# A change to a kernel

A Trainium2 kernel in raw Bass. Each change is traced through the code before it is run; then its result is given, and at the end why.

## The inputs

From the reference program:

~~~python
kernel_name = 'mk_xattn_ffn_d4_seqx_r8_915dc6'
~~~

The reference program's inputs, by name, type and shape:

~~~text
x: float32 [16, 128, 256]
ctx_2048: float32 [16, 128, 256]
mask_Bx1x2048_fk1: float32 [16, 1, 256]
L0_xattn_encoding: float32 [2, 1, 1, 256, 8]
L0_xattn_Wq: float32 [128, 128]
L0_xattn_bq: float32 [128]
L0_xattn_Wk: float32 [128, 128]
L0_xattn_bk: float32 [128]
L0_xattn_Wv: float32 [128, 128]
L0_xattn_bv: float32 [128]
L0_xattn_Wm: float32 [128, 128]
L0_xattn_bm: float32 [128]
L0_ffn_gate_w: float32 [32, 256]
L0_ffn_w1: float32 [32, 256, 176]
L0_ffn_w2: float32 [32, 176, 256]
L0_ffn_w3: float32 [32, 256, 176]
L0_ffn_sw1: float32 [256, 352]
L0_ffn_sw2: float32 [352, 256]
L0_ffn_sw3: float32 [256, 352]
L1_xattn_ln_w: float32 [256]
L1_xattn_ln_b: float32 [256]
L1_xattn_wq: float32 [2048, 256]
L1_xattn_wq_scale: float32 []
L1_xattn_q_in_scale: float32 [256]
L1_xattn_wqx: float32 [2048, 256]
L1_xattn_wqx_scale: float32 []
L1_xattn_qx_in_scale: float32 [256]
L1_xattn_wk: float32 [1024, 256]
L1_xattn_wk_scale: float32 []
L1_xattn_k_in_scale: float32 [256]
L1_xattn_wv: float32 [1024, 256]
L1_xattn_wv_scale: float32 []
L1_xattn_v_in_scale: float32 [256]
L1_xattn_w_kv_x: float32 [2048, 256]
L1_xattn_qln_w: float32 [128]
L1_xattn_qln_b: float32 [128]
L1_xattn_kln_w: float32 [128]
L1_xattn_kln_b: float32 [128]
L1_xattn_qxln_w: float32 [128]
L1_xattn_qxln_b: float32 [128]
L1_xattn_kxln_w: float32 [128]
L1_xattn_kxln_b: float32 [128]
L1_xattn_wproj: float32 [256, 4096]
L1_xattn_proj_w_scale: float32 []
L1_xattn_proj_in_scale: float32 []
L1_xattn_proj_smooth: float32 [4096]
L1_ffn_Wr: float32 [256, 8]
L1_ffn_Wg: float32 [8, 256, 256]
L1_ffn_Wu: float32 [8, 256, 256]
L1_ffn_Wd: float32 [8, 256, 256]
L2_ffn_w_gate: float32 [1024, 256]
L2_ffn_w_up: float32 [1024, 256]
L2_ffn_w_down: float32 [256, 1024]
L2_ffn_ln_weight: float32 [1024]
L3_xattn_Wq: float32 [128, 128]
L3_xattn_bq: float32 [128]
L3_xattn_Wk: float32 [128, 128]
L3_xattn_bk: float32 [128]
L3_xattn_Wv: float32 [128, 128]
L3_xattn_bv: float32 [128]
L3_ffn_w1: float32 [682, 256]
L3_ffn_w3: float32 [682, 256]
L3_ffn_w2: float32 [256, 682]
~~~

## The kernel

This version passes the check below. Parts that the changes do not touch are left out, as marked.

~~~python
from contextlib import ExitStack
import numpy as np
import concourse.bass as bass
from concourse import mybir
F32 = mybir.dt.float32
BF16 = mybir.dt.bfloat16
U16 = mybir.dt.uint16
U32 = mybir.dt.uint32
ALU = mybir.AluOpType
ACT = mybir.ActivationFunctionType
AX = mybir.AxisListType
P = 128
B = 16
D = 256
DC = D // P
BANK = 512
EPS = 1e-5
# ... lines 18 to 20 left out
N_EXP, TOP_K, CAP, INTER = 32, 6, 256, 176
SLOTS = N_EXP * CAP
# ... lines 23 to 28 left out
class Count:
    def __init__(self, sem, base, unit):
        self.sem, self.base, self.unit = sem, base, unit
    def at(self, n):
        return self.base + n * self.unit
class Signals:
    def __init__(self, nc, ctx):
        self.nc, self.ctx, self.shared, self.ends = nc, ctx, {}, {}
        self.taken = {}
    def begin(self):
        self.taken = {}
    def new(self, name):
        sem = self.ctx.enter_context(self.nc.semaphore(name))
        self.ends[sem] = 0
        return sem
    def claim(self, name, n, unit=1, own=False):
        if own:
            sem = self.new(name)
        else:
            words = name.split("_")
            kind = words[1] if words[1] in ("d", "p", "v", "a", "g") else words[0]
            pool, at = self.shared.setdefault(kind, []), self.taken.get(kind, 0)
            if at == len(pool):
                pool.append(self.new(f"{name}_{len(pool)}"))
            sem = pool[at]
            self.taken[kind] = at + 1
        c = Count(sem, self.ends[sem], unit)
        self.ends[sem] += n * unit
        return c
class Chain:
    def __init__(self, engine, sem):
        self.engine, self.sem, self.n = engine, sem, 0
    def mark(self, instruction):
        instruction.then_inc(self.sem, 1)
        self.n += 1
        return self.n
    def after(self, n=None):
        self.engine.wait_ge(self.sem, self.n if n is None else n)
class Core:
    def __init__(self, nc, ctx, A, out):
        self.nc, self.ctx, self.A, self.out = nc, ctx, A, out
        self.sig = Signals(nc, ctx)
        self.bank = [ctx.enter_context(nc.psum_tensor(f"bank{i}", [P, BANK], F32)) for i in range(8)]
        self.X = self.sb("X", [P, B, D])
# ... lines 73 to 85 left out
        self.stages = 0
        sem = lambda n: self.sig.claim(n, 0, own=True).sem
# ... lines 88 to 90 left out
    def sb(self, name, shape, dt=F32, ctx=None):
        return (ctx or self.ctx).enter_context(self.nc.sbuf_tensor(name, shape, dt))
# ... lines 93 to 106 left out
class Load(Stage):
    def __init__(self, k, whole=False):
        self.k, self.whole = k, whole
# ... lines 110 to 133 left out
class Store(Stage):
    def __init__(self, k):
        self.k = k
# ... lines 137 to 147 left out
    for hd in (8, 16):
# ... lines 149 to 161 left out
class TernaryWeights:
    PIECE = 768
    def __init__(self, k, names, width, count, least):
        self.k, self.names, self.width, self.count, self.least = k, names, width, count, least
        self.pieces = [(i, min(self.PIECE, width - i)) for i in range(0, width, self.PIECE)]
    def allocate(self, ctx):
        s = lambda name, shape, dt=F32: self.k.sb(f"{self.names[0]}_{name}", shape, dt, ctx)
        self.w = s("wf", [P, 3, self.width])
        self.w16 = s("w16", [P, 3, self.width], BF16)
        self.sums_, self.sum, self.m, self.inv = s("sums", [P, 3, len(self.pieces)]), s("sum", [P, 3]), s("m", [P, 3]), s("inv", [P, 3])
    def signals(self):
        claim = self.k.sig.claim
        self.d_w = claim("t_d_w", 3, 16)
        self.v_sum = claim("t_v_sum", 1)
        self.v_w16 = claim("t_v_w16", 1)
# ... lines 177 to 179 left out
    def sums(self, v):
# ... lines 181 to 188 left out
        v.tensor_reduce(self.sum[:, :], self.sums_[:, :, :], AX.X, ALU.add).then_inc(self.v_sum.sem, 1)
    def total(self, t, ps):
        t.wait_ge(self.v_sum.sem, self.v_sum.at(1))
# ... lines 192 to 212 left out
                    c.mark(x)
                yield
# ... lines 215 to 222 stand in the diff
        self.NS = self.heads // self.J
        self.ROWS, self.MROWS = 6 * hd, 9 * (layer == 3)
        self.scale = float(hd) ** -0.5
        self.NH = B * self.heads
        self.NST = 3 if layer != 2 else 6
        self.NV = 5 if layer != 2 else 9
        self.NB = 2 if layer != 2 else 4
        self.ctx = ExitStack()
        self.order()
# ... lines 232 to 268 left out
    def allocate(self):
        k, layer, heads = self.k, self.layer, self.heads
# ... lines 271 to 276 left out
        self.V1 = s("V1", [P, self.NV, 2, heads, 32])
# ... lines 278 to 285 left out
        self.cut = k.nc.dram_tensor(f"cut_{layer}", (B, 2, P, 6, D), BF16, kind="Internal").ap()
        self.o_out = k.nc.dram_tensor(f"o_{layer}", (B, heads, 32, D), F32, kind="Internal").ap()
        self.r_out = k.nc.dram_tensor(f"r_{layer}", (B, heads, D), F32, kind="Internal").ap()
# ... lines 289 to 301 left out
    def signals(self):
        claim, NH, layer = self.k.sig.claim, self.NH, self.layer
# ... lines 304 to 312 left out
        self.d_row = [claim(f"a_d_row{i}", NH // 16 * self.J, 16) for i in range(2)]
# ... lines 314 to 319 left out
        self.g_V = claim("a_g_V", 2 * self.NV)
# ... lines 321 to 330 left out
    def loads(self, b):
        i, J = b % self.NST, self.J
        loads = []
        for w, stack in enumerate((self.stack_q, self.stack_k)):
            rows = self.cut[b, w].rearrange("(s j d) c n -> j (d c) s n", j=J, d=self.hd)
# ... lines 336 to 342 left out
    def rows(self, h, more=0):
# ... lines 344 to 346 left out
        A, layer = self.k.A, self.layer
# ... lines 348 to 388 left out
    def rows_of_ones(self, sp):
        sp.wait_ge(self.v_one.sem, self.v_one.at(1))
        for i in range(self.NST):
            for j in range(self.J):
                row = 64 * j + self.ROWS + self.MROWS
                sp.dma_start(self.stack_k[row:row + self.NX, i, :, :],
                             self.one16[:, :].unsqueeze(1).to_broadcast([self.NX, self.NS, D])).then_inc(self.d_one.sem, 16)
    def load_ctx(self, sp, b):
# ... lines 397 to 403 left out
        sp.dma_start(dst, self.k.A["ctx"][:, b, :]).then_inc(self.d_ctx[i].sem, 16)
    def store_cut(self, sp, b):
# ... lines 406 to 409 left out
        sp.dma_start(self.cut[b, 0, :, 0:3, :], q[:, 0:1, :].to_broadcast([P, 3, D])).then_inc(d.sem, 16)
        sp.dma_start(self.cut[b, 1, :, 0:3, :], kk[:, :, :]).then_inc(d.sem, 16)
        sp.dma_start(self.cut[b, 0, :, 3:5, :], q[:, 1:2, :].to_broadcast([P, 2, D])).then_inc(d.sem, 16)
# ... lines 413 to 426 left out
    def load_share(self, sp, b):
# ... lines 428 to 431 left out
        rows = self.o_out[b][:, self.hd, :].rearrange("h (c w) -> h c w", c=P // self.heads)
        sp.dma_start(self.share[:, i, :], rows).then_inc(self.d_share[i].sem, 16)
# ... lines 434 to 437 left out
    def load_O(self, sp, b):
# ... lines 439 to 442 left out
        sp.dma_start(self.num[:, i, :], self.o_out[b][:, 0:self.hd, :]).then_inc(self.d_or[i].sem, 16)
        sp.dma_start(self.den[:, i, :], self.r_out[b].unsqueeze(1).to_broadcast([self.heads, self.hd, D])).then_inc(self.d_or[i].sem, 16)
# ... lines 445 to 456 left out
    def scores(self, t, h, w):
# ... lines 458 to 465 left out
        if second:
# ... lines 467 to 469 left out
            if w % 8 == 0:
                t.wait_ge(self.d_row[g % 2].sem, self.d_row[g % 2].at((g // 2 + 1) * self.J))
            if w >= 3:
                t.wait_ge(self.a_exp.sem, self.a_exp.at(w - 2))
        for n in range(2):
            if first:
                rows, slot = self.rows(h)
# ... lines 477 to 481 left out
            if second:
                rows, slot = self.rows(w, self.NX)
# ... lines 484 to 512 left out
    def side_matmuls(self, t, what, at):
        k, layer, i = self.k, self.layer, at % self.NB
        ps = self.side_bank(t, (what, at))
        if what == "T":
            self.ternary.total(t, ps).then_inc(self.p_m.sem, 1)
# ... lines 518 to 543 left out
    def dve(self, v):
# ... lines 545 to 547 left out
        for t in self.steps():
# ... lines 549 to 556 left out
            if t == 61 and self.ternary:
                self.ternary.means(v, self.filled(v, ("T", 0))).then_inc(self.v_m.sem, 1)
# ... lines 559 to 598 left out
        g, at = divmod(h, 8)
# ... lines 600 to 607 left out
    def side_vectors(self, v, t):
        k, layer, X, c = self.k, self.layer, self.k.X, self.k.dve
        at = self.starts(t, 0)
        if at is not None:
            gain = self.scale if layer == 2 else 1.0
# ... lines 613 to 618 stand in the diff
            c.after()
            v.tensor_scalar(m[:, 2:3], m[:, 1:2], EPS, gain ** -2, ALU.add, ALU.mult).then_inc(self.v_var.sem, 1)
        at = self.starts(t, 4)
# ... lines 622 to 627 left out
                v.wait_ge(self.p_m.sem, self.p_m.at(self.uses["X" if layer == 0 else "Q", at - self.NB] + 1))
            dst = self.QK[:, i, 0, :] if layer == 2 else self.xn[:, i, :]
            v.tensor_scalar(dst, X[:, at, :], m[:, 0:1], m[:, 3:4], ALU.subtract, ALU.mult).then_inc(self.v_x.sem, 1)
        for w, what, after in ((1, "C", 7), (0, "X", 10)):
# ... lines 632 to 640 left out
        at = self.starts(t, 9)
# ... lines 642 to 648 left out
        at = self.ended(t, self.VALUES + 14)
# ... lines 650 to 659 left out
        at = self.ended(t, self.SUM)
# ... lines 661 to 669 left out
        at = self.ended(t, self.SUM + 3)
# ... lines 671 to 694 left out
        for side, rows in enumerate(([(0, 0), (0, 0), (0, 0), (1, 0), (1, 0), (2, 0), None, None, None],
                                     [(0, 1), (1, 1), (2, 1), (0, 1), (1, 1), (0, 1), (0, 2), (1, 2), (2, 2)])):
# ... lines 697 to 704 left out
    def copy_maxima(self, a, g):
        a.wait_ge(self.p_m.sem, self.p_m.at(self.uses["N", g] + 1))
        if g >= 2:
            a.wait_ge(self.d_row[g % 2].sem, self.d_row[g % 2].at(g // 2 * self.J))
        a.copy(self.nm_T[:, g % 2, :], self.k.bank[7][0:8 * self.NX, 0:P].bitcast(BF16)).then_inc(self.a_nm.sem, 1)
    def store_maxima(self, a, g):
        b, first = divmod(8 * g, self.heads)
# ... lines 712 to 716 left out
        for j in range(self.J):
            row = 64 * j + self.ROWS + self.MROWS
            a.dma_start(self.stack_q[row:row + self.NX, b % self.NST, slots, :],
                        self.nm_T[j * n * self.NX:(j + 1) * n * self.NX, g % 2, :]).then_inc(self.d_row[g % 2].sem, 16)
# ... lines 721 to 728 stand in the diff
            a.copy(self.V1[:, i, :, :, 0:self.hd], ps[:, 0:D].rearrange("p (n h d) -> p n h d", n=2, h=self.heads)).then_inc(self.a_V.sem, 1)
            return
        for n in range(2):
            x = a.activation(self.V1[:, i, n, :, 0:self.hd], ps[:, n * P:(n + 1) * P].rearrange("p (h d) -> p h d", h=self.heads),
# ... lines 733 to 742 left out
    def first_part(self, a, b):
# ... lines 744 to 751 left out
        if b >= self.NB:
            a.wait_ge(self.d_cut[i].sem, self.d_cut[i].at(5 * (b // self.NB)))
# ... lines 754 to 764 stand in the diff
            at = self.starts(t, 0)
            if at is not None:
# ... lines 767 to 772 stand in the diff
                    g.wait_ge(self.v_m.sem, self.v_m.at(self.by_dve[what, at] + 1))
                    x, y = self.QK[:, at % self.NB, w, :], self.t1[:, at % self.NB, w, :]
# ... lines 775 to 785 left out
            at = self.ended(t, self.SUM + 2)
# ... lines 787 to 792 stand in the diff
        part = [self.nm_part[:, i, :, :, j, :] for j in range(self.NX)]
# ... lines 794 to 803 left out
class Combine:
    def __init__(self, k):
        self.k = k
    def allocate(self, ctx):
        self.slot = self.k.sb("slot", [P, B, TOP_K], U32, ctx)
        self.wts = self.k.sb("wts", [P, B, 8], F32, ctx)
    def signals(self):
        claim = self.k.sig.claim
        self.d_row = [claim(f"c_d_row{j}", B, 16, own=True) for j in range(TOP_K)]
        self.v_add = claim("c_v_add", B * TOP_K, own=True)
    def gather(self, g, rows, b, j):
        if b:
            g.wait_ge(self.v_add.sem, self.v_add.at(TOP_K * (b - 1) + j + 1))
        at = bass.IndirectOffsetOnAxis(ap=self.slot[:, b, j:j + 1], axis=0)
        g.indirect_dma_start(rows[:, j, :], None, self.k.obuf, at, bounds_check=SLOTS, oob_is_err=False).then_inc(self.d_row[j].sem, 16)
    def add(self, v, rows, b, j):
        X = self.k.X
        v.wait_ge(self.d_row[j].sem, self.d_row[j].at(b + 1))
        if j:
            v.wait_ge(self.v_add.sem, self.v_add.at(TOP_K * b + j))
        v.scalar_tensor_tensor(X[:, b, :], rows[:, j, :], self.wts[:, b, j:j + 1], X[:, b, :], ALU.mult, ALU.add).then_inc(self.v_add.sem, 1)
class Fp8Weights:
# ... lines 826 to 829 left out
    def __init__(self, k):
        self.k = k
        self.cuts = [(j, c_, col) for j, (name, at, width) in enumerate(self.PARTS)
                     for c_ in range(DC) for col in range(at, at + width, self.STG)]
    def allocate(self, ctx):
        s = lambda name, shape, dt=F32: self.k.sb(f"f_{name}", shape, dt, ctx)
        self.lnwb = s("lnwb", [P, 2, D])
        self.ins, self.rins = s("ins", [P, 4, DC]), s("rins", [P, 4, DC])
        self.hln = s("hln", [P, 8])
        self.ws, self.ws2, self.wins = s("ws", [P, 6]), s("ws2", [P, 6]), s("wins", [P, 4, DC])
        self.smooth, self.rsmooth = s("smooth", [P, 2 * HEADS1]), s("rsmooth", [P, 2 * HEADS1])
        self.w3 = s("w3", [P, 3, DC, self.NW], BF16)
        self.wkv, self.wmean = s("wkv", [P, DC, 2 * self.NK]), s("wmean", [P, DC, GROUPS1])
    def allocate_staging(self, ctx):
        s = lambda name, n: self.k.sb(f"f_{name}", [P, n, self.STG], F32, ctx)
        self.stage, self.rest = s("stage", 2), s("rest", 3)
        self.mean = self.k.sb("f_mean", [P, 2, self.STG // HD1], F32, ctx)
    def signals(self):
        claim, n = self.k.sig.claim, len(self.cuts)
        self.d_par, self.v_par = claim("f_d_par", 6, 16), claim("f_v_par", 1)
        self.d_kv = claim("f_d_kv", 1, 16)
        self.d_st = [claim(f"f_d_st{i}", n // 2, 16) for i in range(2)]
        self.a_scaled, self.v_centred, self.a_w0, self.v_rest, self.a_w1, self.v_w2 = (
            claim(f"f_{x}", n) for x in ("a_scaled", "v_centred", "a_w0", "v_rest", "a_w1", "v_w2"))
    def load_parameters(self, sp):
        A = self.k.A
# ... lines 856 to 859 left out
    def load(self, sp, n):
# ... lines 861 to 863 left out
        sp.dma_start(self.stage[:, n % 2, :], self.k.A["w_in"][:, c_, col:col + self.STG]).then_inc(self.d_st[n % 2].sem, 16)
# ... lines 865 to 881 left out
        for at in (0, 4):
# ... lines 883 to 895 left out
        a.activation(x, x, ACT.Copy, scale=self.wins[:, j, c_:c_ + 1]).then_inc(self.a_scaled.sem, 1)
# ... lines 897 to 925 left out
TILES = SLOTS // P
class MoeTop6(Stage):
    NG = 4
# ... lines 929 to 935 left out
    def __init__(self, k, combine, fp8):
        self.k, self.combine, self.fp8 = k, combine, fp8
        self.ctx = ExitStack()
    def allocate(self):
        k, NG = self.k, self.NG
# ... lines 941 to 944 left out
        with ExitStack() as c:
            s = lambda name, shape, dt=F32: k.sb(f"m_{name}", shape, dt, c)
# ... lines 947 to 950 left out
            self.ex, self.total = s("ex", [P, NG, N_EXP]), s("total", [P, N_EXP])
# ... lines 952 to 958 stand in the diff
            self.keep, self.where = s("keep", [P, NG, N_EXP]), s("where", [P, NG, N_EXP])
            self.slotf = s("slotf", [P, B, TOP_K])
# ... lines 961 to 963 left out
        with ExitStack() as c:
            s = lambda name, shape, dt=F32: k.sb(f"m_{name}", shape, dt, c)
# ... lines 966 to 969 left out
        self.rows_out = k.obuf[0:SLOTS, :].rearrange("(e s p) d -> e p s d", e=N_EXP, p=P)
        self.signals()
    def signals(self):
        claim, G = self.k.sig.claim, self.GROUPS
# ... lines 974 to 976 left out
        self.v_hot, self.p_who, self.v_who, self.v_token = claim("m_v_hot", G), claim("m_p_who", G + 1), claim("m_v_who", G), claim("m_v_token", 1)
# ... lines 978 to 987 left out
        self.d_oe = [claim(f"m_d_oe{r}", E // 2, 16) for r in range(2)]
# ... lines 989 to 993 left out
    def sp(self, sp):
        A = self.k.A
# ... lines 996 to 999 left out
        sp.dma_start(self.count[:, :], A["c_count"]).then_inc(self.d_par.sem, 16)
        sp.dma_start(self.lane[:, :], A["c_lane"]).then_inc(self.d_par.sem, 16)
# ... lines 1002 to 1096 left out
    def tokens(self, t, g):
        ps = self.k.bank[0]
        t.wait_ge(self.v_hot.sem, self.v_hot.at(g + 1))
# ... lines 1100 to 1160 left out
        for ps, at, w, done in ((pa[:, 0:CAP], 0, P, None), (pa[0:self.W13 - 2 * P, CAP:2 * CAP], 2 * P, self.W13 - 2 * P, self.p_ea),
                                (pb[:, 0:CAP], P, P, self.p_eb)):
# ... lines 1163 to 1178 left out
    def dve(self, v):
        k, c, X, G = self.k, self.k.dve, self.k.X, self.GROUPS
        for n in range(3):
            self.moments(v, n)
            if n:
                self.normalise(v, n - 1)
# ... lines 1185 to 1191 stand in the diff
        self.choose(v, 0)
        self.slots(v, 0)
# ... lines 1194 to 1241 left out
        at = slice(bs[0], bs[-1] + 1)
# ... lines 1243 to 1248 left out
    def spread(self, a, n):
        return a.unsqueeze(len(a.shape)).to_broadcast(list(a.shape) + [n])
    def weights(self, v, g):
        c, NG = self.k.dve, self.NG
# ... lines 1253 to 1258 left out
        v.tensor_tensor(e, lg, self.spread(ntop[:, sl, 0], N_EXP), ALU.subtract).then_inc(self.v_lg.sem, 1)
    def choose(self, v, g):
        c, NG = self.k.dve, self.NG
# ... lines 1262 to 1289 left out
    def slots(self, v, g):
        c, NG = self.k.dve, self.NG
        sl = slice(NG * g, NG * (g + 1))
        slot, hot = self.combine.slot, self.hot
# ... lines 1294 to 1301 left out
        c.mark(v.tensor_tensor(hot[:, :, :, :], hot[:, :, :, :], self.where[:, :, :].unsqueeze(2).to_broadcast([P, NG, TOP_K, N_EXP]),
                               ALU.mult))
        c.after()
        c.mark(v.tensor_reduce(self.slotf[:, sl, :], hot[:, :, :, :], AX.X, ALU.add))
        c.after()
        v.tensor_scalar(slot[:, sl, :], self.slotf[:, sl, :], float(SLOTS), None, ALU.add).then_inc(self.v_slot.sem, 1)
    def places(self, v, g):
# ... lines 1309 to 1314 stand in the diff
        c.mark(v.tensor_scalar(self.cut[:, 0, :, :], slot, 7, None, ALU.logical_shift_right))
        c.mark(v.tensor_scalar(self.cut[:, 1, :, :], slot, P - 1, None, ALU.bitwise_and))
# ... lines 1317 to 1334 stand in the diff
        v.wait_ge(self.p_who.sem, self.p_who.at(g + 1))
# ... lines 1336 to 1356 left out
        X, b = self.k.X, 4 * g + 2 * pair
# ... lines 1358 to 1370 left out
    def expert_copy(self, v, e):
        i = e % 2
        v.wait_ge(self.p_ed.sem, self.p_ed.at(e + 1))
        if e >= 2:
            v.wait_ge(self.d_oe[i].sem, self.d_oe[i].at(e // 2))
        v.tensor_copy(self.oe[:, i, :, :].rearrange("p s d -> p (s d)"), self.k.bank[4 + i][:, :]).then_inc(self.v_oe.sem, 1)
    def act(self, a):
# ... lines 1378 to 1404 left out
        for i in range(2):
            a.wait_ge(self.d_oe[i].sem, self.d_oe[i].at(N_EXP // 2))
# ... lines 1407 to 1433 left out
    def store(self, a, e):
        i = e % 2
        a.wait_ge(self.v_oe.sem, self.v_oe.at(e + 1))
        a.dma_start(self.rows_out[e], self.oe[:, i, :, :]).then_inc(self.d_oe[i].sem, 16)
    def pool(self, g):
# ... lines 1439 to 1445 left out
        for e in range(N_EXP):
# ... lines 1447 to 1449 left out
            for s_ in range(2):
# ... lines 1451 to 1466 stand in the diff
        self.xn, self.xnT = s("xn", [P, B, D]), s("xnT", [P, 2, DC, NG, P])
        self.wr, self.expert = s("wr", [P, DC, NE]), s("expert", [P, N_EXP])
        self.count, self.lane = s("count", [P, P]), s("lane", [P, 1])
# ... lines 1470 to 1480 stand in the diff
        self.in_tile, self.at_place = s("in_tile", [P, B, 2, 2, NT], BF16), s("at_place", [P, B, 2, P], BF16)
        self.who, self.listed, self.token = s("who", [2 * NT, P]), s("listed", [P, 2, NT]), s("token", [P, NT], U32)
        self.ownf, self.own = s("ownf", [1, NT]), s("own", [1, NT], mybir.dt.int32)
        self.stats, self.mv, self.rstd = s("stats", [P, B, 6]), s("mv", [P, B, 2]), s("rstd", [P, B])
# ... lines 1485 to 1509 stand in the diff
        sp.dma_start(self.expert[:, :], A["c_expert"]).then_inc(self.d_par.sem, 16)
        sp.dma_start(self.trif[:, :], A["c_tri"]).then_inc(self.d_par.sem, 16)
        sp.dma_start(self.count[:, :], A["c_count"]).then_inc(self.d_par.sem, 16)
        sp.dma_start(self.lane[:, :], A["c_lane"]).then_inc(self.d_par.sem, 16)
# ... lines 1514 to 1520 left out
        for j in range(self.NT):
            r = j % self.RO
            sp.wait_ge(self.v_oe.sem, self.v_oe.at(j + 1))
            sp.dma_start(self.rows_out[j * P:(j + 1) * P, :], self.oe[:, r, :]).then_inc(self.d_oe[r].sem, 16)
    def pe(self, t):
# ... lines 1526 to 1535 left out
        t.wait_ge(self.v_own.sem, self.v_own.at(1))
        own = {}
# ... lines 1538 to 1577 left out
    def totals(self, t):
        t.matmul(self.k.bank[6][:, 0:self.NE], self.ones16[:, :], self.before[:, B, :], start=True, stop=True).then_inc(self.p_all.sem, 1)
    def tokens(self, t):
        n, last = 2 * self.NT, 2 * B - 1
        t.wait_ge(self.v_hot.sem, self.v_hot.at(1))
# ... lines 1583 to 1589 left out
    def rows_T(self, t, j):
        ps = self.k.bank[j % 2]
        t.wait_ge(self.d_xe[j % self.RX].sem, self.d_xe[j % self.RX].at(j // self.RX + 1))
# ... lines 1593 to 1633 left out
    def dve(self, v):
# ... lines 1635 to 1649 left out
        for i in range(self.NT + 3):
            if 0 <= i - 1 < self.NT:
                self.product(v, i - 1)
            if i >= 3:
# ... lines 1654 to 1661 stand in the diff
        for b in bs:
            c.mark(v.bn_stats(self.stats[:, b, :], X[:, b, :]))
# ... lines 1664 to 1678 left out
        c, X = self.k.dve, self.k.X
# ... lines 1680 to 1686 left out
    def choose(self, v, g):
        c, NE, NG, top, pr = self.k.dve, self.NE, self.NG, self.top, self.pr
# ... lines 1689 to 1698 left out
        v.tensor_tensor(pr[:, 0, sl], top[:, sl, 1], top[:, sl, 0], ALU.subtract).then_inc(self.v_df.sem, 1)
# ... lines 1700 to 1723 left out
    def slots(self, v, g):
        c, NG, NE, sl = self.k.dve, self.NG, self.NE, slice(4 * g, 4 * g + 4)
# ... lines 1726 to 1730 left out
        v.tensor_copy(self.slot[:, sl, :], self.slotf[:, sl, :]).then_inc(self.v_slot.sem, 1)
# ... lines 1732 to 1738 left out
    def counting(self, *shape):
        n = self.count[:, 0:shape[-1]]
        for _ in shape[1:]:
            n = n.unsqueeze(1)
        return n.to_broadcast([P] + list(shape))
    def spread(self, a, n):
        return a.unsqueeze(len(a.shape)).to_broadcast(list(a.shape) + [n])
    def layout(self, v):
        c, NE, NT = self.k.dve, self.NE, self.NT
        n, before = self.tiles[:, 0, :], self.tiles[:, 1, :]
        v.wait_ge(self.p_all.sem, self.p_all.at(1))
        v.tensor_scalar(n, self.k.bank[6][:, 0:NE], (P - 1) / 2.0, 1.0 / P, ALU.add, ALU.mult).then_inc(self.v_all.sem, 1)
        v.wait_ge(self.v_all.sem, self.v_all.at(1))
# ... lines 1752 to 1758 left out
    def list_tokens(self, v):
        c, NT, tile = self.k.dve, self.NT, self.in_tile
# ... lines 1761 to 1770 left out
        v.tensor_scalar(tile[:, :, :, 0, :], tile[:, :, :, 0, :], self.lane[:, 0:1], None, ALU.mult).then_inc(self.v_hot.sem, 1)
        self.owners(v)
        v.wait_ge(self.p_who.sem, self.p_who.at(1))
        v.tensor_copy(self.who[:, :], self.k.bank[7][0:2 * NT, 0:P]).then_inc(self.v_who.sem, 1)
        v.wait_ge(self.p_list.sem, self.p_list.at(1))
        v.tensor_copy(self.listed[:, :, :].rearrange("p m n -> p (m n)"), self.k.bank[6][:, 0:2 * NT]).then_inc(self.v_list.sem, 1)
        v.wait_ge(self.v_list.sem, self.v_list.at(1))
        v.scalar_tensor_tensor(self.token[:, :], self.listed[:, 1, :], float(P), self.listed[:, 0, :], ALU.mult,
                               ALU.add).then_inc(self.v_token.sem, 1)
    def owners(self, v):
        c, NE, NT = self.k.dve, self.NE, self.NT
        c.mark(v.tensor_tensor(self.past[:, :, :], self.incl[0:1, 0:NE - 1].unsqueeze(1).to_broadcast([1, NT, NE - 1]),
                               self.count[0:1, 0:NT].unsqueeze(2).to_broadcast([1, NT, NE - 1]), ALU.is_le))
        c.after()
        c.mark(v.tensor_reduce(self.ownf[:, :], self.past[:, :, :], AX.X, ALU.add))
        c.after()
# ... lines 1787 to 1794 stand in the diff
        c.mark(v.reciprocal(pr[:, 2, :], pr[:, 0, :]))
        c.after()
        c.mark(v.tensor_tensor(pr[:, 3, :], pr[:, 1, :], pr[:, 2, :], ALU.mult))
# ... lines 1798 to 1807 left out
    def copy_out(self, v, j):
        r = j % self.RO
        v.wait_ge(self.p_dn.sem, self.p_dn.at(j + 1))
# ... lines 1811 to 1823 stand in the diff
                self.copy_T(a, g)
            if g >= 1:
                self.exp(a, g - 1)
        for i in range(self.NT + 2):
            if i < self.NT:
                self.copy_rows(a, i)
            if 0 <= i - 1 < self.NT:
# ... lines 1831 to 1841 left out
    def exp(self, a, g):
        sl = slice(self.NG * g, self.NG * (g + 1))
        a.wait_ge(self.v_df.sem, self.v_df.at(g + 1))
        a.activation(self.pr[:, 1, sl], self.pr[:, 0, sl], ACT.Exp).then_inc(self.a_df.sem, 1)
    def copy_rows(self, a, j):
        a.wait_ge(self.p_xT.sem, self.p_xT.at(j + 1))
        if j >= self.RT:
            a.wait_ge(self.p_up.sem, self.p_up.at(j - self.RT + 1))
        a.copy(self.xeT[:, j % self.RT, :, :].rearrange("p c t -> p (c t)"), self.k.bank[j % 2][:, 0:D]).then_inc(self.a_xT.sem, 1)
# ... lines 1851 to 1860 left out
    def pool(self, g):
# ... lines 1862 to 1867 left out
        for j in range(self.NT):
            r = j % self.RX
            if j >= self.RX:
                g.wait_ge(self.p_xT.sem, self.p_xT.at(j - self.RX + 1))
# ... lines 1872 to 1888 stand in the diff
        self.k, self.ternary = k, ternary
        self.ctx = ExitStack()
    def allocate(self):
        I = self.I
        s = lambda name, shape, dt=F32: self.k.sb(f"b_{name}", shape, dt, self.ctx)
        self.lnw = s("lnw", [P, I])
        self.wgate, self.wup = (self.ternary.w16[:, j, :].rearrange("p (c i) -> p c i", c=DC) for j in range(2))
        self.wdown = self.ternary.w16[:, 2, :].rearrange("p (c d) -> p c d", c=self.IC)
        self.stats, self.mv = s("stats", [P, B, 6]), s("mv", [P, B, 4])
        self.xn, self.xq, self.xqT = s("xn", [P, 2, D]), s("xq", [P, 2, D], BF16), s("xqT", [P, 3, D], BF16)
        self.sc = s("sc", [P, B, 12])
        self.sil, self.h, self.sq = s("sil", [P, 2, BANK]), s("h", [P, 4, I]), s("sq", [P, I])
        self.hq, self.hqT = s("hq", [P, 2, I], BF16), s("hqT", [P, 2, I], BF16)
        self.signals()
    def signals(self):
        claim = self.k.sig.claim
        self.d_par = claim("d_par", 1, 16)
        self.v_var, self.g_pow = claim("v_var", B), claim("g_rstd", B)
        self.v_rx, self.a_rx, self.v_xq, self.p_xT, self.a_xT = (claim(n, B) for n in ("b_v_rx", "b_a_rx", "b_v_xq", "p_tr", "a_T"))
        self.p_ua, self.p_ub, self.a_sil, self.v_h = (claim(n, 2 * B) for n in ("p_ua", "p_ub", "a_sg", "v_h"))
        self.a_sq, self.v_ms, self.g_ms = (claim(n, B) for n in ("b_a_sq", "b_v_ms", "b_g_ms"))
        self.v_rh, self.a_rh, self.v_hq, self.p_hT, self.a_hT = (claim(n, B) for n in ("b_v_rh", "b_a_rh", "b_v_hq", "b_p_hT", "b_a_hT"))
        self.p_dn, self.v_dn = claim("p_dn", B), claim("v_dn", B)
# ... lines 1912 to 1916 left out
    def pe(self, t):
        t.wait_ge(self.ternary.v_w16.sem, self.ternary.v_w16.at(1))
# ... lines 1919 to 1961 left out
        k, c, X, sc, wm = self.k, self.k.dve, self.k.X, self.sc, self.ternary.m
# ... lines 1963 to 2079 left out
class TernaryFfn(Stage):
    NG, HT = 4, HT3
    def __init__(self, k, ternary):
        self.k, self.ternary = k, ternary
        self.ctx = ExitStack()
    def allocate(self):
        HT = self.HT
        s = lambda name, shape, dt=F32: self.k.sb(f"t_{name}", shape, dt, self.ctx)
        w16 = self.ternary.w16
        self.w1, self.w3 = (w16[:, j, :].rearrange("p (c i) -> p c i", c=DC) for j in range(2))
        self.w2 = w16[:, 2, :].rearrange("p (c d) -> p c d", c=HT)
        self.stats, self.mv, self.rstd = s("stats", [P, B, 6]), s("mv", [P, B, 2]), s("rstd", [P, B])
        self.xn, self.xf, self.xr = s("xn", [P, B, D]), s("xf", [P, 2, DC, BANK]), s("xr", [P, DC, BANK])
        self.xs, self.gs = s("xs", [P, 2, 3, DC, BANK], BF16), s("gs", [P, 2, 3, HT, BANK], BF16)
        self.sg, self.gf, self.gr = s("sg", [P, 2, BANK]), s("gf", [P, 3, BANK]), s("gr", [P, 3, BANK])
        self.signals()
    def signals(self):
        claim, NG, HT = self.k.sig.claim, self.NG, self.HT
        self.v_var, self.g_rstd, self.v_n = claim("v_var", 1), claim("g_rstd", 1), claim("v_n", B)
        self.p_tr, self.a_T = claim("p_tr", B // 2), claim("a_T", B // 2)
        self.a_x0, self.v_x1, self.a_x1, self.v_x2 = (claim(n, NG) for n in ("t_a_x0", "t_v_x1", "t_a_x1", "t_v_x2"))
        self.p_ua, self.p_ub, self.a_sg, self.v_g = (claim(n, NG * HT) for n in ("p_ua", "p_ub", "a_sg", "v_h"))
        self.a_g0, self.v_g1, self.a_g1, self.v_g2 = (claim(n, NG * HT) for n in ("t_a_g0", "t_v_g1", "t_a_g1", "t_v_g2"))
        self.p_dn, self.v_dn = claim("p_dn", 2 * NG), claim("v_dn", 2 * NG)
# ... lines 2104 to 2107 left out
    def pe(self, t):
        self.transposes(t, 0, 0)
        self.transposes(t, 0, 1)
        t.wait_ge(self.ternary.v_w16.sem, self.ternary.v_w16.at(1))
# ... lines 2112 to 2151 left out
        c, X = self.k.dve, self.k.X
# ... lines 2153 to 2178 left out
        X, c = self.k.X, self.k.dve
# ... lines 2180 to 2211 left out
    def add(self, v, g, pair):
        X, b = self.k.X, 4 * g + 2 * pair
        x = X[:, b:b + 2, :].rearrange("p b d -> p (b d)")
        v.wait_ge(self.p_dn.sem, self.p_dn.at(2 * g + pair + 1))
        v.scalar_tensor_tensor(x, self.k.bank[4 + pair][:, :], self.ternary.m[:, 2:3], x, ALU.mult, ALU.add).then_inc(self.v_dn.sem, 1)
# ... lines 2217 to 2268 left out
class Fp8Attention(Stage):
# ... lines 2270 to 2279 left out
    def __init__(self, k, combine, fp8):
        self.k, self.combine, self.fp8 = k, combine, fp8
        self.ctx = ExitStack()
# ... lines 2283 to 2305 left out
    def kind(item):
# ... lines 2307 to 2321 left out
    def allocate(self):
# ... lines 2323 to 2333 left out
        self.rows = s("rows", [P, TOP_K, D])
# ... lines 2335 to 2338 left out
    def signals(self):
        claim, NU = self.k.sig.claim, self.NU
        count = {c: sum(self.kind(x) == c for x in self.items) for c in "NVO"}
        self.d_pj = claim("f_d_pj", 8, 16, own=True)
        self.d_ctx = [claim(f"a_d_ctx{i}", B // 2, 16) for i in range(2)]
        self.v_eps = claim("f_v_eps", 1)
        self.v_var, self.g_rstd, self.v_n = claim("v_var", 2 * B), claim("g_rstd", 2 * B), claim("v_n", B)
        self.v_zm, self.g_z, self.v_z = (claim(f"f_{n}", B) for n in ("v_zm", "g_z", "v_z"))
        self.p_turn, self.a_turn = claim("p_tr", len(self.turn_of)), claim("a_T", len(self.turn_of))
        self.p_pj = claim("p_ua", len(self.items))
        self.a_sq, self.v_hv, self.v_hn = claim("a_sg", count["N"]), claim("f_v_hv", count["N"]), claim("f_v_hn", count["N"])
        self.g_hr, self.a_V, self.v_out = claim("f_g_hr", count["N"]), claim("f_a_V", count["V"]), claim("v_dn", count["O"])
        self.p_S, self.v_max, self.a_exp, self.v_rs, self.g_P, self.p_o, self.a_cb, self.v_cm, self.g_c, self.v_cb = (
            claim(n, NU) for n in ("a_p_S", "a_v_max", "a_a_exp", "f_v_rs", "f_g_P", "a_p_O", "f_a_cb", "f_v_cm", "f_g_c", "f_v_cb"))
# ... lines 2353 to 2416 left out
        t.wait_ge(self.a_turn.sem, self.a_turn.at(self.turn_of["P", u] + 1))
# ... lines 2418 to 2562 left out
    def scale_heads(self, v, item):
# ... lines 2564 to 2570 left out
        v.tensor_tensor(by_head(self.raw[:, r, :]), by_head(self.bank_of[item][:, :]),
                        self.factors(item).unsqueeze(2).to_broadcast([P, self.HPB, HD1]), ALU.mult).then_inc(self.v_hn.sem, 1)
# ... lines 2573 to 2593 left out
        at = lambda x: x.rearrange("p (r n) -> p r n", r=3)
        v.tensor_tensor(at(self.cb[:, u % self.NCB, :]), at(self.cf[:, :]), steps, ALU.subtract).then_inc(self.v_cb.sem, 1)
    def add(self, v, item):
        X, b, n = self.k.X, item[0], self.by_kind[item]
        v.wait_ge(self.p_pj.sem, self.p_pj.at(self.index[item] + 1))
        if item[2]:
            v.wait_ge(self.v_out.sem, self.v_out.at(n))
        v.scalar_tensor_tensor(X[:, b, :], self.bank_of[item][:, 0:D], self.fp8.ws2[:, 5:6], X[:, b, :],
                               ALU.mult, ALU.add).then_inc(self.v_out.sem, 1)
# ... lines 2603 to 2640 left out
            a.wait_ge(self.p_turn.sem, self.p_turn.at(self.turn_of["P", u - 3] + 1))
# ... lines 2642 to 2718 left out
    def round_z(self, g, b):
        zb, zm, zq = self.z_flat(b)
        g.wait_ge(self.v_zm.sem, self.v_zm.at(b + 1))
        if b + 1 < B:
            g.wait_ge(self.combine.v_add.sem, self.combine.v_add.at(TOP_K * (b + 1) + 4))
# ... lines 2724 to 2730 left out
    def divide(self, g, u):
        pm = self.Pm[:, u % 3, :].rearrange("p (h t) -> p h t", h=self.HPB)
        g.wait_ge(self.v_rs.sem, self.v_rs.at(u + 1))
        g.tensor_tensor(pm, pm, self.rs[:, u % 3, :].unsqueeze(2).to_broadcast([P, self.HPB, P]), ALU.mult).then_inc(self.g_P.sem, 1)
# ... lines 2735 to 2738 left out
def program(nc, A, out, stages=range(8)):
    with ExitStack() as ctx:
        k = Core(nc, ctx, A, out)
        plan = [Load(k, 0 not in stages)]
        l2 = TernaryWeights(k, ("w_gate", "w_up", "w_down"), DC * I2, D * I2, EPS)
        l3 = TernaryWeights(k, ("w1_L3", "w3_L3", "w2_L3"), DC * HT3 * P, D * HID3, 0.0)
        def stage(s):
            k.sig.begin()
            s.allocate()
            s.ctx.close()
            plan.append(s)
        if 0 in stages:
            stage(Attention(k, 0, None))
        if 1 in stages:
            with ExitStack() as memory:
                combine, fp8 = Combine(k), Fp8Weights(k)
                combine.allocate(memory)
# ... lines 2756 to 2767 stand in the diff
                l3.allocate(memory)
                stage(Attention(k, 3, l3))
                stage(TernaryFfn(k, l3))
# ... lines 2771 to 2802 left out
def arrays_of(inp):
    a = {k: np.asarray(v) for k, v in inp.items()}
    rows = lambda x: np.ascontiguousarray(np.transpose(x, (1, 0, 2)))
# ... lines 2806 to 2868 left out
~~~

## The check

Each version is built for the chip and then run in the instruction-level simulator with its race detector on. The run must end, and the outputs must be finite and agree with the reference within bounds. A version can fail by a data race, a semaphore race, a deadlock, NaN or inf, wrong values, a read of memory that it has not written, or a refusal by the build. The simulator fills memory that was never written with NaN and refuses most reads of bytes that still belong to an earlier tile. The race detector takes semaphore waits and drains, with what follows from them, as order. Queue order serves between TensorE's matmuls and transposes, except in the row-tile case below; on another engine it does not order a compute instruction's write after an earlier compute instruction's read, whatever the distance. It also counts as data races, when nothing orders them, two engines on one PSUM bank and 32-partition quadrant, reads included; two matmuls from different row tiles of one tiling mode into one bank and quadrant; and two Pool instructions in which different Q7 cores both read or both write the same 16 partitions, the cores being counted from each operand's start partition. A wait on an engine's compute instruction covers its earlier compute instructions. Most reads of SBUF or PSUM bytes last written under another tensor's name are refused, padding included.

## Change 1, to the kernel above

~~~diff
--- before.py
+++ after.py
@@ -215,8 +215,8 @@
 class Attention(Stage):
     NX = 3
     LEAD, TURNED, EXP, VALUES, SUM = 40, 21, 22, 24, 53
-    def __init__(self, k, layer, ternary):
-        self.k, self.layer, self.ternary = k, layer, ternary
+    def __init__(self, k, layer, ternary, pairs=None):
+        self.k, self.layer, self.ternary, self.pairs = k, layer, ternary, pairs
         self.hd = hd = 16 if layer == 2 else 8
         self.heads = P // hd
         self.J = 2 if hd == 8 else 1
@@ -613,6 +613,8 @@
             st, m = self.stats[:, at, :], self.mv[:, at, :]
             if layer == 0 and at % 4 == 0:
                 v.wait_ge(k.d_x[at // 4].sem, k.d_x[at // 4].at(1))
+            if self.pairs:
+                self.pairs.add(v, at)
             c.mark(v.bn_stats(st, X[:, at, :]))
             c.after()
             c.mark(v.bn_aggr(m[:, 0:2], st))
@@ -721,8 +723,8 @@
     def copy_V(self, a, b):
         i, ps = b % self.NV, self.k.bank[7]
         a.wait_ge(self.p_m.sem, self.p_m.at(self.uses["V", b] + 1))
-        if b == 0:
-            a.wait_ge(self.g_V.sem, self.g_V.at(2 * self.NV))
+        if b < self.NV:
+            a.wait_ge(self.g_V.sem, self.g_V.at(2 * b + 2))
         if b >= self.NV:
             a.wait_ge(self.p_O.sem, self.p_O.at((b - self.NV + 1) * self.heads // 4))
         if self.layer != 3:
@@ -754,11 +756,10 @@
         a.copy(self.parts[:, i, :, 0, :], self.QK[:, i, :, :]).then_inc(self.a_p0.sem, 1)
     def pool(self, g):
         k, layer, c = self.k, self.layer, self.k.pool
-        for i in range(self.NV):
-            g.memset(self.V1[:, i, :, :, :], 0.0).then_inc(self.g_V.sem, 1)
-            g.wait_ge(self.g_V.sem, self.g_V.at(2 * i + 1))
-            g.memset(self.V1[:, i, :, :, self.hd:self.hd + 1], 1.0).then_inc(self.g_V.sem, 1)
         g.wait_ge(k.v_const.sem, k.v_const.at(3))
+        if self.pairs:
+            self.pairs.gather(g, 0)
+            self.pairs.gather(g, 1)
         for t in self.steps():
             if self.eighth(t, 1) is not None:
                 self.cut_maxima(g, self.eighth(t, 1))
@@ -767,6 +768,10 @@
                 m = self.mv[:, at, :]
                 g.wait_ge(self.v_var.sem, self.v_var.at(at + 1))
                 g.tensor_tensor(m[:, 3:4], m[:, 2:3], k.half_pow[:, 0:1], ALU.pow).then_inc(self.g_pow.sem, 1)
+                if at < self.NV:
+                    self.clear_V(g, at)
+                if self.pairs and at + 2 < B:
+                    self.pairs.gather(g, at + 2)
             for w, what, after in ((1, "C", 8), (0, "X", 11)):
                 at = self.starts(t, after)
                 if at is not None and layer == 0:
@@ -787,6 +792,10 @@
             if at is not None and layer != 0:
                 g.wait_ge(self.v_on.sem, self.v_on.at(at + 1))
                 g.tensor_tensor(k.X[:, at, :], k.X[:, at, :], self.On[:, at % self.NB, :], ALU.add).then_inc(self.g_X.sem, 1)
+    def clear_V(self, g, i):
+        g.memset(self.V1[:, i, :, :, :], 0.0).then_inc(self.g_V.sem, 1)
+        g.wait_ge(self.g_V.sem, self.g_V.at(2 * i + 1))
+        g.memset(self.V1[:, i, :, :, self.hd:self.hd + 1], 1.0).then_inc(self.g_V.sem, 1)
     def cut_maxima(self, g, n):
         i, c = n % 2, self.k.pool
         nm, rest = self.nm[:, i], self.nm_rest[:, :, :, :]
@@ -952,7 +961,7 @@
             self.topi, self.topf, self.ntop = s("topi", [P, B, 8], U32), s("topf", [P, B, 8]), s("ntop", [P, B, 2])
             self.hot = s("hot", [P, NG, TOP_K, N_EXP])
             self.hit = s("hit", [P, self.GROUPS + 1, 1 + NG, N_EXP], BF16)
-            self.count, self.count16, self.lane = s("count", [P, P]), s("count16", [P, P], BF16), s("lane", [P, 1])
+            self.count, self.lane = s("count", [P, P]), s("lane", [P, 1])
             self.cut, self.cutf = s("cut", [P, 2, NG, TOP_K], U32), s("cutf", [P, 2, NG, TOP_K])
             self.in_tile, self.at_place = s("in_tile", [P, NG, TOP_K, 2, TILES], BF16), s("at_place", [P, NG, TOP_K, P], BF16)
             self.who = s("who", [P, P])
@@ -1185,7 +1194,6 @@
         self.normalise(v, 2)
         v.wait_ge(self.d_par.sem, self.d_par.at(6))
         c.mark(v.tensor_copy(self.tri[:, :], self.trif[:, :]))
-        c.mark(v.tensor_copy(self.count16[:, :], self.count[:, :]))
         c.mark(v.memset(self.hit[:, 0, 0, :], 0.0))
         v.tensor_copy(self.ones16[:, :], k.ones[:, :]).then_inc(self.v_one.sem, 1)
         self.weights(v, 0)
@@ -1309,6 +1317,7 @@
         c, NG = self.k.dve, self.NG
         sl = slice(NG * g, NG * (g + 1))
         slot, tile = self.combine.slot[:, sl, :], self.in_tile
+        counting = lambda n: self.count[:, 0:n].unsqueeze(1).unsqueeze(1).to_broadcast([P, NG, TOP_K, n])
         v.wait_ge(self.v_slot.sem, self.v_slot.at(g + 1))
         if g:
             v.wait_ge(self.p_who.sem, self.p_who.at(g))
@@ -1317,18 +1326,13 @@
         c.after()
         c.mark(v.tensor_copy(self.cutf[:, :, :, :], self.cut[:, :, :, :]))
         c.after()
-        c.mark(v.tensor_tensor(tile[:, :, :, 0, :], self.count[:, 0:TILES].unsqueeze(1).unsqueeze(1).to_broadcast([P, NG, TOP_K, TILES]), self.spread(self.cutf[:, 0, :, :], TILES), ALU.is_equal))
+        c.mark(v.tensor_tensor(tile[:, :, :, 0, :], counting(TILES), self.spread(self.cutf[:, 0, :, :], TILES), ALU.is_equal))
         c.after()
         for i in range(NG):
             c.mark(v.tensor_scalar(tile[:, i, :, 1, :], tile[:, i, :, 0, :], float(NG * g + i), None, ALU.mult))
         c.after()
         c.mark(v.tensor_scalar(tile[:, :, :, 0, :], tile[:, :, :, 0, :], self.lane[:, 0:1], None, ALU.mult))
-        for n in range(NG * TOP_K):
-            i, j = divmod(n, TOP_K)
-            x = v.tensor_scalar(self.at_place[:, i, j, :], self.count16[:, :], self.cutf[:, 1, i, j:j + 1], None, ALU.is_equal)
-            if n < NG * TOP_K - 1:
-                c.mark(x)
-        x.then_inc(self.v_hot.sem, 1)
+        v.tensor_tensor(self.at_place[:, :, :, :], counting(P), self.spread(self.cutf[:, 1, :, :], P), ALU.is_equal).then_inc(self.v_hot.sem, 1)
         c.after()
     def gather_tokens(self, v, g):
         ps = self.k.bank[0][:, 0:P]
@@ -1451,16 +1455,49 @@
                 at = bass.IndirectOffsetOnAxis(ap=self.token[:, 2 * e + s_:2 * e + s_ + 1], axis=0)
                 g.indirect_dma_start(self.xe[:, r, s_, :], None, self.k.xbuf, at, bounds_check=B * P - 1,
                                      oob_is_err=False).then_inc(self.d_xe[r].sem, 16)
+class Pairs:
+    RO, RR = 4, 4
+    def __init__(self, k):
+        self.k = k
+        self.rows_out = k.nc.dram_tensor("top2_out", (MoeTop2.NT * P, D), F32, kind="Internal").ap()
+    def allocate(self, ctx):
+        s = lambda name, shape, dt=F32: self.k.sb(f"pair_{name}", shape, dt, ctx)
+        self.place, self.pr, self.rows = s("place", [P, B, 2], U32), s("pr", [P, 4, B]), s("rows", [P, self.RR, 2, D])
+        self.oe = self.rows[:, :, 0, :]
+    def signals(self):
+        claim, NT = self.k.sig.claim, MoeTop2.NT
+        self.n_oe = [-(-(NT - i) // self.RO) for i in range(self.RO)]
+        self.d_oe = [claim(f"pair_d_oe{i}", self.n_oe[i], 16, own=True) for i in range(self.RO)]
+        self.d_row = [claim(f"pair_d_row{i}", B // self.RR * 2, 16, own=True) for i in range(self.RR)]
+        self.v_sum = claim("pair_v_sum", B, own=True)
+    def gather(self, g, b):
+        r = b % self.RR
+        if b == 0:
+            for i in range(self.RO):
+                g.wait_ge(self.d_oe[i].sem, self.d_oe[i].at(self.n_oe[i]))
+        if b >= self.RR:
+            g.wait_ge(self.v_sum.sem, self.v_sum.at(b - self.RR + 1))
+        for j in range(2):
+            at = bass.IndirectOffsetOnAxis(ap=self.place[:, b, j:j + 1], axis=0)
+            g.indirect_dma_start(self.rows[:, r, j, :], None, self.rows_out, at, bounds_check=MoeTop2.NT * P - 1,
+                                 oob_is_err=False).then_inc(self.d_row[r].sem, 16)
+    def add(self, v, b):
+        X, c, r = self.k.X, self.k.dve, b % self.RR
+        v.wait_ge(self.d_row[r].sem, self.d_row[r].at(2 * (b // self.RR + 1)))
+        c.mark(v.scalar_tensor_tensor(X[:, b, :], self.rows[:, r, 0, :], self.pr[:, 2, b:b + 1], X[:, b, :], ALU.mult, ALU.add))
+        c.after()
+        v.scalar_tensor_tensor(X[:, b, :], self.rows[:, r, 1, :], self.pr[:, 3, b:b + 1], X[:, b, :],
+                               ALU.mult, ALU.add).then_inc(self.v_sum.sem, 1)
+        v.wait_ge(self.v_sum.sem, self.v_sum.at(b + 1))
 class MoeTop2(Stage):
     NE, HC, LIMIT, NG = 8, 2, 7.0, 4
     GROUPS = B // NG
     NT = (2 * B * P + NE * (P - 1)) // P
-    RX, RT, RO, RR = 6, 3, 4, 4
-    def __init__(self, k):
-        self.k = k
+    RX, RT, RO = 6, 3, Pairs.RO
+    def __init__(self, k, pairs):
+        self.k, self.pairs, self.rows_out = k, pairs, pairs.rows_out
         self.ctx = ExitStack()
         self.rows_in = k.xbuf.rearrange("(b p) d -> p b d", p=P)
-        self.rows_out = k.nc.dram_tensor("top2_out", (self.NT * P, D), F32, kind="Internal").ap()
     def allocate(self):
         NE, NG, HC, NT = self.NE, self.NG, self.HC, self.NT
         s = lambda name, shape, dt=F32: self.k.sb(f"n_{name}", shape, dt, self.ctx)
@@ -1470,11 +1507,11 @@
         self.trif, self.tri, self.ones16 = s("trif", [P, P]), s("tri", [P, P], BF16), s("ones16", [P, P], BF16)
         self.lg = s("lg", [P, 2, NG, NE])
         self.top, self.topi, self.topf = s("top", [P, B, 8]), s("topi", [P, B, 8], U32), s("topf", [P, B, 8])
-        self.pr = s("pr", [P, 4, B])
+        self.pr = self.pairs.pr
         self.hot, self.hotw = s("hot", [P, B, 2, NE]), s("hotw", [P, B, 2, NE])
         self.hit, self.before = s("hit", [P, B, NE], BF16), s("before", [P, B + 1, NE], BF16)
         self.where = s("where", [P, NG, NE])
-        self.slotf, self.slot, self.place = s("slotf", [P, B, 2]), s("slot", [P, B, 2], U32), s("place", [P, B, 2], U32)
+        self.slotf, self.slot = s("slotf", [P, B, 2]), s("slot", [P, B, 2], U32)
         self.cut, self.cutf = s("cut", [P, 2, B, 2], U32), s("cutf", [P, 2, B, 2])
         self.upto, self.tiles, self.incl = s("upto", [P, NE, NE]), s("tiles", [P, 2, NE]), s("incl", [P, NE])
         self.past = s("past", [1, NT, NE - 1])
@@ -1485,25 +1522,24 @@
         self.wgu, self.wd = s("wgu", [P, NE, DC, 2 * D]), s("wd", [P, NE, HC, D])
         self.xe, self.xeT = s("xe", [P, self.RX, D]), s("xeT", [P, self.RT, DC, P])
         self.sg, self.h, self.hT = s("sg", [P, 2, D]), s("h", [P, 2, D]), s("hT", [P, 2, HC, P])
-        self.oe, self.rows = s("oe", [P, self.RO, D]), s("rows", [P, self.RR, 2, D])
+        self.oe = self.pairs.oe
         self.signals()
     def signals(self):
         claim, G, NT = self.k.sig.claim, self.GROUPS, self.NT
         self.d_par, self.d_w = claim("d_par", 5, 16), claim("n_d_w", 2 * self.NE, 16)
         self.d_rows = claim("n_d_rows", G, 16)
         self.d_xe = [claim(f"n_d_xe{i}", -(-(NT - i) // self.RX), 16, own=True) for i in range(self.RX)]
-        self.d_oe = [claim(f"n_d_oe{i}", -(-(NT - i) // self.RO), 16) for i in range(self.RO)]
-        self.d_row = [claim(f"n_d_row{i}", B // self.RR * 2, 16, own=True) for i in range(self.RR)]
+        self.pairs.signals()
+        self.d_oe = self.pairs.d_oe
         self.v_one, self.v_var, self.g_rstd, self.v_n = claim("n_v_one", 1), claim("v_var", G), claim("g_rstd", G), claim("v_n", G)
         self.p_tr, self.a_T = claim("p_tr", 2 * G), claim("a_T", 2 * G)
         self.p_lg, self.v_lg, self.v_df, self.a_df, self.v_hit, self.p_cnt, self.v_cnt, self.v_slot = (
             claim(n, G) for n in ("p_lg", "v_lg", "n_v_df", "n_a_df", "n_v_hit", "n_p_cnt", "n_v_cnt", "n_v_slot"))
-        self.p_all, self.v_all, self.v_own, self.v_place = (claim(n, 1) for n in ("n_p_all", "n_v_all", "n_v_own", "n_v_place"))
+        self.p_all, self.v_all, self.v_own = (claim(n, 1) for n in ("n_p_all", "n_v_all", "n_v_own"))
         self.v_hot, self.p_who, self.v_who, self.p_list, self.v_list, self.v_token = (
             claim(n, 1) for n in ("n_v_hot", "n_p_who", "n_v_who", "n_p_list", "n_v_list", "n_v_token"))
         self.p_xT, self.a_xT, self.p_up, self.a_sg, self.v_h, self.p_hT, self.a_hT, self.p_dn, self.v_oe = (
             claim(n, NT) for n in ("n_p_xT", "n_a_xT", "p_ua", "a_sg", "v_h", "n_p_hT", "n_a_hT", "p_dn", "n_v_oe"))
-        self.v_sum = claim("n_v_sum", B)
     def sp(self, sp):
         A = self.k.A
         sp.dma_start(self.wr[:, :, :], A["Wr"]).then_inc(self.d_par.sem, 16)
@@ -1654,8 +1690,6 @@
                 self.copy_out(v, i - 3)
             if i == 1:
                 self.places(v)
-        for b in range(B):
-            self.add(v, b)
     def moments(self, v, g):
         c, X = self.k.dve, self.k.X
         bs, sl = range(4 * g, 4 * g + 4), slice(4 * g, 4 * g + 4)
@@ -1787,8 +1821,7 @@
         v.tensor_copy(self.own[:, :], self.ownf[:, :]).then_inc(self.v_own.sem, 1)
     def places(self, v):
         c, pr = self.k.dve, self.pr
-        v.scalar_tensor_tensor(self.place[:, :, :], self.cutf[:, 0, :, :], float(P), self.cutf[:, 1, :, :], ALU.mult,
-                               ALU.add).then_inc(self.v_place.sem, 1)
+        c.mark(v.scalar_tensor_tensor(self.pairs.place[:, :, :], self.cutf[:, 0, :, :], float(P), self.cutf[:, 1, :, :], ALU.mult, ALU.add))
         v.wait_ge(self.a_df.sem, self.a_df.at(self.GROUPS))
         c.mark(v.tensor_scalar(pr[:, 0, :], pr[:, 1, :], 1.0, None, ALU.add))
         c.after()
@@ -1811,13 +1844,6 @@
         if j >= self.RO:
             v.wait_ge(self.d_oe[r].sem, self.d_oe[r].at(j // self.RO))
         v.tensor_copy(self.oe[:, r, :], self.k.bank[6 + j % 2][:, 0:D]).then_inc(self.v_oe.sem, 1)
-    def add(self, v, b):
-        X, c, r = self.k.X, self.k.dve, b % self.RR
-        v.wait_ge(self.d_row[r].sem, self.d_row[r].at(2 * (b // self.RR + 1)))
-        c.mark(v.scalar_tensor_tensor(X[:, b, :], self.rows[:, r, 0, :], self.pr[:, 2, b:b + 1], X[:, b, :], ALU.mult, ALU.add))
-        c.after()
-        v.scalar_tensor_tensor(X[:, b, :], self.rows[:, r, 1, :], self.pr[:, 3, b:b + 1], X[:, b, :],
-                               ALU.mult, ALU.add).then_inc(self.v_sum.sem, 1)
     def act(self, a):
         for g in range(self.GROUPS + 1):
             if g < self.GROUPS:
@@ -1872,17 +1898,6 @@
             at = bass.IndirectOffsetOnAxis(ap=self.token[:, j:j + 1], axis=0)
             g.indirect_dma_start(self.xe[:, r, :], None, self.k.xbuf, at, bounds_check=B * P - 1,
                                  oob_is_err=False).then_inc(self.d_xe[r].sem, 16)
-        g.wait_ge(self.v_place.sem, self.v_place.at(1))
-        for r in range(self.RO):
-            g.wait_ge(self.d_oe[r].sem, self.d_oe[r].at(-(-(self.NT - r) // self.RO)))
-        for b in range(B):
-            r = b % self.RR
-            if b >= self.RR:
-                g.wait_ge(self.v_sum.sem, self.v_sum.at(b - self.RR + 1))
-            for j in range(2):
-                at = bass.IndirectOffsetOnAxis(ap=self.place[:, b, j:j + 1], axis=0)
-                g.indirect_dma_start(self.rows[:, r, j, :], None, self.rows_out, at, bounds_check=self.NT * P - 1,
-                                     oob_is_err=False).then_inc(self.d_row[r].sem, 16)
 class Bitnet(Stage):
     I, IC = I2, I2 // P
     def __init__(self, k, ternary):
@@ -2756,12 +2771,14 @@
                 fp8.allocate(memory)
                 stage(MoeTop6(k, combine, fp8))
                 stage(Fp8Attention(k, combine, fp8))
-        if 3 in stages:
-            stage(MoeTop2(k))
-        if 4 in stages:
-            with ExitStack() as memory:
+        with ExitStack() as memory:
+            pairs = Pairs(k) if 3 in stages else None
+            if 3 in stages:
+                pairs.allocate(memory)
+                stage(MoeTop2(k, pairs))
+            if 4 in stages:
                 l2.allocate(memory)
-                stage(Attention(k, 2, l2))
+                stage(Attention(k, 2, l2, pairs))
                 stage(Bitnet(k, l2))
         if 6 in stages:
             with ExitStack() as memory:
~~~

### Trace

1. Hunks in order.
 - `Attention.__init__` takes `pairs`.
 - `side_vectors` calls `pairs.add(v, at)` before `bn_stats` (X, `pair_rows`, `pr`, `v_sum`).
 - `copy_V` waits on `g_V.at(2b+2)` for each b < NV.
 - `pool` drops the opening memset loop, issues gathers 0 and 1, then per `at` runs `clear_V` and gather at+2.
 - `clear_V` is new.
 - MoeTop6 loses `count16`; `at_place` becomes one `tensor_tensor`.
 - `Pairs` is new: `place`, `pr`, `rows`, `d_oe`, `d_row`, `v_sum`; `oe` is a view of `rows`.
 - MoeTop2 loses its combine tail, `v_place` and its own `oe`, `rows`, `place`, `pr`.
 - `program` scopes `pairs` over stages 3 and 4.

2. `copy_V` and `clear_V`. Layer 2 has NV = 9, the others 5. `clear_V(g, i)` increments `g_V` twice, giving 2i+2, the value ACT awaits for b = i. For b = 0 the wait is 2, for b = 4 it is 10, for b = 8 it is 18 = 2·NV, the claimed count. The zero memset and the ones memset overlap at column hd; `g.wait_ge(self.g_V.sem, self.g_V.at(2 * i + 1))` orders them. ACT writes 0:hd after both. From b = NV on, `p_O` guards the slot as before. Only Pool increments `g_V`, so no foreign increment can meet these waits.

3. Can ACT wait for a clear that Pool never reaches? Pool clears slot b at `starts(t, 0)` for b, just after `v_var.at(b+1)`. The V product of b needs the normalised x, if the left-out lines are as assumed here, and that needs `m[:, 3:4]` from the pow directly before `clear_V`. So the clear sits earlier in Pool's program than anything that depends on copy b, and no cycle appears in the printed lines.

4. MoeTop6 `places`. `counting(P)` is [128, 4, 6, 128] over `count` [P, P] with zero steps. `spread(cutf[:, 1], P)` has the same shape, and the output `at_place` is bf16 [P, 4, 6, 128]. The tile comparison already has this three-free-dimension form with 64 columns. Values 0 to 127 compare exactly and the result is 0 or 1. `cutf` was closed by `c.after()`; `count` by `d_par.at(6)`.

5. May the next group overwrite `cutf` or `at_place` while this instruction reads or PE reads? It carries `v_hot`; PE's `tokens` waits on `v_hot.at(g+1)`, and the next `places` opens with `p_who.at(g)`. This transitively covers the read, as well as the preceding `tile` scaling, because a wait on `v_hot` covers earlier DVE work. No remaining printed line names `count16`.

6. `Pairs` counts. NT = (4096 + 1016)//128 = 39. `n_oe` = 10, 10, 10, 9. Tiles j = 0, 4, ..., 36 use slot 0 (ten); j = 3, ..., 35 use slot 3 (nine). SP's stores increment the same Count objects, since `self.d_oe = self.pairs.d_oe`. Each `d_row` receives 4 batches × 2 gathers = 8 increments of 16, and `add` awaits 2, 4, 6, 8. Full multiples of 16 are what the Trainium skill's DMA page requires before data counts as landed. Two DMAs share one count, but the wait demands all 32 and the next batch in that slot is issued only after `v_sum`, so a partial count cannot satisfy it.

7. `oe` aliases `rows[:, r, 0, :]`. Could a gather overwrite a slot whose store is in flight? `gather(g, 0)` waits for all four final `d_oe` counts before any gather, and Pool's later gathers follow that wait. The `j = 1` half was never written before. All are writes under `pair_rows`, so no name mismatch arises. The DRAM rows read by gathers are also all stored by then.

8. With `v_place` gone, who orders Pool's reading of `place`? `places(v)` runs at i == 1, before any `copy_out` (i >= 3). Each store waits on `v_oe`, and Pool waits for the store's completion. DVE's `place` write precedes `copy_out` on its queue and the `v_oe` wait covers it. Closed by `g.wait_ge(self.d_oe[i].sem, ...)`.

9. `pr` in `add`. Column 2, the reciprocal, was followed by `c.after()`; column 3 was marked, and `add`'s `c.after()` follows the first multiply and covers it before the second reads it. `pair_pr` stays allocated through stage 4.

10. Gather and add by hand. Pool issues 0 and 1. DVE adds 0: awaits `d_row[0]` 32, first multiply, `c.after()`, second, `v_sum` 1, then waits and runs `bn_stats`, so X is settled. Pool at `at = 0` issues gather 2 after `v_var.at(1)`. At `at = 2` it issues gather 4 into slot 0 awaiting `v_sum` 1, already met. At `at = 13` it issues gather 15 into slot 3 awaiting `v_sum.at(12)`, add 11 done, met. At 14 and 15 no gather is issued. DVE's add 15 awaits `d_row[3]` 8·16, issued two batches earlier: no cycle.

11. X writes. Batch b is written in stage 4 only before its own `bn_stats`; the Pool residual add to X for b comes at SUM+2, after `v_on`. In the printed lines no other layer 2 instruction reads X of b earlier.

12. The removed tail took waits with it: Pool's `d_oe` and `v_sum` (moved), `v_place` (step 8), DVE's `d_row` (moved). Were they what kept Attention's buffers off MoeTop2's live bytes? The hand-over between stages is in left-out lines. The DMAs still flying at the end of MoeTop2 are the `oe` stores, whose source lives in `pairs` and is not reused. The `xe` gathers are awaited by PE. `d_oe` and `v_sum` are own semaphores, so late increments cannot meet a shared count of Attention.

13. Space and semaphores. `pairs` holds 8192 + 256 + 128 = 8576 bytes per partition, now also beside l2, Attention 2 and Bitnet. MoeTop2 together with `pairs` shrinks by 4096 as `oe` is folded into `rows`. Attention's total cannot be formed. Five more semaphores are own (four `d_oe`, `v_sum`) while some claims on shared ones go; that total is likewise not printed.

14. Weighing: every moved read has a closing line. The riskiest new access is the first gather into `rows`, over bytes the `oe` stores read; `gather`'s four `d_oe` waits close it. The remaining doubt is SBUF room in stage 4 and the unseen hand-over. The forecast is that the version should pass.

Verdict before the run: it passes the check (chance of passing: 78 in 100).

### Result

The version passed the check.

## Why change 1 passed

A near version failed with a data race:

~~~text
RaceCondition: Single-core race (core 0)
WRITE(a2_stack_k) without proper synchronization with prior op READ(n_oe) that updates pair_d_oe0 to 160, but this WRITE only waited on pair_d_oe0 >= 144. Both are SDMA packets (numbered per (queue, engine) ring, over the whole run, in the order their producers registered them): prior is packets on HWDGE queue of SP (qSPDynamicHW) engines 0,1,2,3,4,5,6,7,8,9,10,11,12,13,14,15 (#463 on engine 0); current is packets on HWDGE queue of SP (qSPDynamicHW) engines 0,1,2 (#473 on engine 0): the two DMAs spray these bytes over their engines differently (or the simulator does not know which engine moves [cut]
[cut]
~~~

From that version to this one:

~~~diff
--- before.py
+++ after.py
@@ -1464,4 +1464,5 @@
         s = lambda name, shape, dt=F32: self.k.sb(f"pair_{name}", shape, dt, ctx)
         self.place, self.pr, self.rows = s("place", [P, B, 2], U32), s("pr", [P, 4, B]), s("rows", [P, self.RR, 2, D])
+        self.oe = self.rows[:, :, 0, :]
     def signals(self):
         claim, NT = self.k.sig.claim, MoeTop2.NT
@@ -1522,5 +1523,5 @@
         self.xe, self.xeT = s("xe", [P, self.RX, D]), s("xeT", [P, self.RT, DC, P])
         self.sg, self.h, self.hT = s("sg", [P, 2, D]), s("h", [P, 2, D]), s("hT", [P, 2, HC, P])
-        self.oe = s("oe", [P, self.RO, D])
+        self.oe = self.pairs.oe
         self.signals()
     def signals(self):
~~~

The risky spot is the stage boundary. The old `MoeTop2.pool` waited for every `d_oe` count before its last gathers. This change moves those waits into `Pairs.gather(g, 0)`, which Attention runs on Pool, so SP starts Attention with no such wait of its own in the printed lines.

In the near version `self.oe = s("oe", [P, self.RO, D])` belonged to MoeTop2's memory, whose bytes Attention 2 takes over. The message shows it: the write to `a2_stack_k` had waited only for `pair_d_oe0 >= 144`, while the store reading `n_oe` raises it to 160. Slot 0 has ten stores (10 × 16 = 160). DVE's `copy_out` for j = 36 waits for nine (144), so the last store stayed uncovered. The writer is likely `rows_of_ones`: it covers NX = 3 partitions and the message gives engines 0, 1, 2.

Here `self.oe = self.rows[:, :, 0, :]` keeps the store source in `pairs`, allocated through stage 4. After the last store is issued only the gathers rewrite it, after all four `d_oe` waits. The deciding rule: the completion semaphore's full count shows that a transfer is done (the Trainium skill's page on DMA), and one queue does not order two DMAs that, as the message puts it, "spray these bytes over their engines differently".

The trace in hindsight. Steps 7 and 12 decided it: step 12 asks whether the removed waits kept Attention's buffers off live bytes and answers that the `oe` source "lives in `pairs` and is not reused"; step 7 closes the later reuse by the gathers. Recounted and agreeing: NT = 39, `n_oe` 10, 10, 10, 9, 8576 bytes for `pairs`, 4096 saved, `v_sum` 12 for gather 15. Step 3's "The V product of b needs the normalised x" is wrong: in the left-out lines that product reads the context, and step 3's conclusion rests on the order of Pool's program and on Pool's waits before the clear not depending on copy b. Step 13 left SBUF room and the semaphore total open; step 12 left the hand-over open. The pass settles all three for the build and simulator, and the near run shows that the hand-over does not itself cover the last stores. A run on the chip: not run.

To carry over. When waits for outgoing DMAs move from the end of one stage into the next, check that the DMA's source bytes stay allocated until the moved wait, because an engine other than the waiting one may start a write to reused bytes first.
